# A change to a kernel

A Trainium2 kernel in Tile for eight cores. Each change is traced through the code before it is run; then its result is given, and at the end why.

## The inputs

From the reference program:

~~~python
kernel_name = 'mk_recurrent_d1_jaxref_r4_4f911b'
~~~

The reference program's inputs, by name, type and shape, before any split over the cores:

~~~text
L0_attn_X: bfloat16 [2, 2048, 512]
L0_attn_ln_g: bfloat16 [512]
L0_attn_ln_b: bfloat16 [512]
L0_attn_Wq: bfloat16 [512, 512]
L0_attn_bq: bfloat16 [512]
L0_attn_Wk: bfloat16 [512, 512]
L0_attn_bk: bfloat16 [512]
L0_attn_Wv: bfloat16 [512, 512]
L0_attn_bv: bfloat16 [512]
L0_attn_Wo: bfloat16 [512, 512]
L0_attn_bo: bfloat16 [512]
L0_ffn_w_fc: bfloat16 [1280, 512]
L0_ffn_w_proj: bfloat16 [512, 1280]
~~~

## The kernel

This version passes the check below.

~~~python
import math
import concourse.bass as bass
from concourse import mybir
from concourse.libnrt import TRN2_NUM_CORES_PER_NODE, PhysicalAddress
from concourse.masks import make_identity
from concourse.libnrt import get_dma_mask_from_physical, logical_to_physical_core_id
from concourse.kernels.custom_comms.operand import DstId, remote_transfer
AF = mybir.ActivationFunctionType
ALU = mybir.AluOpType
AX = mybir.AxisListType
F32 = mybir.dt.float32
BF16 = mybir.dt.bfloat16
PSUM = bass.MemoryType.PSUM
GROUP = [list(range(8))]
D = 512
H = 1280
EPS = 1e-5
SHIFT = 88.0
SHIFT0 = 60.0
DELTA = EPS * EPS / (1.0 + EPS)
RS_MIN = 1e-32
GUARD_ENG = mybir.ALL_ENGINES
NODE = TRN2_NUM_CORES_PER_NODE
PHASES = [
    (256, 512, [[0, 1], [2, 3], [4, 5], [6, 7], [9, 8], [10, 12, 11], [13, 14, 15]]),
    (128, 256, [[0, 1, 2, 3], [5, 4, 6, 7]]),
    (0, 128, [[1, 0, 2, 3]]),
]
def input_shard_spec():
    ax = ("core_b", "hbm")
    return {"L0_ffn_w_fc": (None, ax), "L0_ffn_w_proj": (ax, None)}
def _phys(lg, node_id_4):
    return logical_to_physical_core_id(lg, node_id_4, trn_type="TRN2")
def _phys_table():
    a = [_phys(i, 0) for i in range(NODE)]
    b = [_phys(i, 1) for i in range(NODE)]
    return a == b
def _arms(tc):
    same = _phys_table()
    return tc.SwitchCoreId([mybir.EngineType.Pool], n=NODE if same else 4 * NODE)
def _engines(ps, pds, per):
    masks = [get_dma_mask_from_physical(ps, pd) for pd in pds]
    taken, res = 0, [0] * len(pds)
    for i in sorted(range(len(pds)), key=lambda i: bin(masks[i]).count("1")):
        free = masks[i] & ~taken
        mine = [e for e in range(16) if free >> e & 1][:per]
        assert len(mine) == per
        res[i] = sum(1 << e for e in mine)
        taken |= res[i]
    return res
def _dst(pd):
    pa = PhysicalAddress.from_phys(pd)
    return DstId(rid=pa.rid, pnc=pa.pnc)
def kernel(tc, ins, outs):
    nc = tc.nc
    X = ins["L0_attn_X"]
    out = outs[0]
    pid = nc.partition_id()
    bb = pid // 4
    rr = pid % 4
    with (
        tc.manual_schedule(),
        tc.tile_pool(name="const", bufs=1) as cp,
        tc.tile_pool(name="big", bufs=1) as bp,
        tc.tile_pool(name="P", bufs=3) as Pp,
        tc.tile_pool(name="Pd", bufs=1) as Pd,
        tc.tile_pool(name="S", bufs=3, space=PSUM) as sp,
        tc.tile_pool(name="av", bufs=1, space=PSUM) as ap_,
        tc.tile_pool(name="misc", bufs=1, space=PSUM) as mp,
    ):
        pre_cm = tc.tile_pool(name="pre", bufs=1)
        pre = pre_cm.__enter__()
        xt = bp.tile([128, 4, D], BF16, name="xt")
        xv = X.rearrange("b (t p r) d -> p b r t d", r=4, p=128)
        for t in (0, 2):
            nc.sync.dma_start(
                out=xt[:, t : t + 2, :],
                in_=xv[:, bass.ds(bb, 1), bass.ds(rr, 1), t : t + 2, :].rearrange("p a c t d -> p (a c t) d"),
            )
        wk = pre.tile([128, 4, D], BF16, name="wk")
        wv = pre.tile([128, 4, D], BF16, name="wv")
        wq = pre.tile([128, 4, D], BF16, name="wq")
        wo = bp.tile([128, 4, D], BF16, name="wo")
        lng = cp.tile([128, 4], BF16, name="lng")
        lnb = cp.tile([128, 4], BF16, name="lnb")
        bq = cp.tile([128, 4], BF16, name="bq")
        bk = cp.tile([128, 4], BF16, name="bk")
        bvb = cp.tile([128, D], BF16, name="bvb")
        bob = cp.tile([128, D], BF16, name="bob")
        wfl = bp.tile([128, 2, 5, 128], BF16, name="wfl")
        wpl = bp.tile([128, 2, 128, 5], BF16, name="wpl")
        def wview(n):
            return ins[n].rearrange("(c p) n -> p c n", p=128)
        nc.sync.dma_start(out=wk[:], in_=wview("L0_attn_Wk"))
        nc.sync.dma_start(out=wv[:], in_=wview("L0_attn_Wv"))
        nc.sync.dma_start(out=bvb[:], in_=ins["L0_attn_bv"][:].partition_broadcast(128))
        nc.sync.dma_start(out=wq[:], in_=wview("L0_attn_Wq"))
        nc.sync.dma_start(out=wfl[:], in_=ins["L0_ffn_w_fc"].rearrange("(s p k) d -> p s k d", s=2, k=5))
        nc.sync.dma_start(
            out=wpl[:].rearrange("d s p k -> d (s p k)"), in_=ins["L0_ffn_w_proj"][:, :]
        )
        onesb = cp.tile([128, 512], BF16, name="onesb")
        nc.vector.memset(onesb[:], 1.0)
        warm = cp.tile([128, 1], F32, name="warm")
        nc.scalar.activation(warm[:], onesb[:, 0:1], AF.Sqrt)
        delta = cp.tile([128, 1], F32, name="delta")
        nc.vector.memset(delta[:], DELTA)
        ident = cp.tile([128, 128], BF16, name="ident")
        make_identity(nc, ident[:])
        with nc.allow_non_contiguous_dma(reason="small vectors"):
            for tl, n in ((lng, "L0_attn_ln_g"), (lnb, "L0_attn_ln_b"), (bk, "L0_attn_bk"), (bq, "L0_attn_bq")):
                nc.gpsimd.dma_start(out=tl[:], in_=ins[n].rearrange("(c p) -> p c", p=128))
        masks = cp.tile([128, 4, 32], BF16, name="masks")
        nc.gpsimd.memset(masks[:], 3.0e38)
        for rp in range(4):
            if rp > 0:
                nc.gpsimd.affine_select(
                    out=masks[32 * rp : 32 * rp + 32, 0:rp, :],
                    in_=masks[32 * rp : 32 * rp + 32, 0:rp, :],
                    pattern=[[0, rp], [1, 32]], compare_op=ALU.is_gt, fill=0.0, base=0, channel_multiplier=-1,
                )
            nc.gpsimd.affine_select(
                out=masks[32 * rp : 32 * rp + 32, rp:4, :],
                in_=masks[32 * rp : 32 * rp + 32, rp:4, :],
                pattern=[[0, 4 - rp], [1, 32]], compare_op=ALU.is_ge, fill=0.0, base=0, channel_multiplier=-1,
            )
        part = cp.tile([128, 2], F32, name="part")
        onesf = cp.tile([128, 128], F32, name="onesf")
        nc.gpsimd.memset(onesf[:], 1.0)
        nind = cp.tile([128, 128], BF16, name="nind")
        nc.gpsimd.memset(nind[:], 0.0)
        for h in range(4):
            nc.gpsimd.memset(nind[32 * h : 32 * h + 32, 32 * h : 32 * h + 32], -1.0)
        capr = cp.tile([128, 128], F32, name="capr")
        nc.gpsimd.memset(capr[:], 0.0)
        nc.gpsimd.memset(capr[:, 0:1], 1.0e30)
        nc.gpsimd.memset(capr[:, 1:2], 20.0)
        msk = cp.tile([128, 32], BF16, name="msk")
        XgT = pre.tile([128, 4, D], BF16, name="XgT")
        xnT = bp.tile([128, 4, D], BF16, name="xnT")
        xn = pre.tile([128, 4, D], BF16, name="xn")
        KS = pre.tile([128, 4, D], BF16, name="KS")
        VS = pre.tile([128, 4, 4, 4, 33], BF16, name="VS")
        QT = bp.tile([128, 4, D], BF16, name="QT")
        KA = bp.tile([128, 4, 4, D], BF16, name="KA")
        VA = bp.tile([128, 4, 4, 4, 4, 33], BF16, name="VA")
        nc.gpsimd.memset(VS[:].rearrange("p m t h d -> p (m t h) d")[:, :, 32:33], 1.0)
        gsm = cp.tile([128, 4], F32, name="gsm")
        lngf = cp.tile([128, 4], F32, name="lngf")
        lnbf = cp.tile([128, 4], F32, name="lnbf")
        bqf = cp.tile([128, 4], F32, name="bqf")
        bkf = cp.tile([128, 4], F32, name="bkf")
        wfS = bp.tile([128, 10, 128], BF16, name="wfS")
        wpS = bp.tile([128, 10, 128], BF16, name="wpS")
        tf = bp.tile([128, H], BF16, name="tf")
        tp_ = bp.tile([128, H], BF16, name="tp_")
        tg = bp.tile([128, H], BF16, name="tg")
        wfA = bp.tile([128, 4, 10, 128], BF16, name="wfA")
        wpA = bp.tile([128, 4, 10, 128], BF16, name="wpA")
        pall = cp.tile([128, 8, 2], F32, name="pall")
        mrow = cp.tile([128, 4, 128], BF16, name="mrow")
        wps = mp.tile([128, D], F32, name="wps", tag="m")
        def keep_warm(n):
            for _ in range(n):
                nc.tensor.matmul(wps[:], lhsT=onesb[:, 0:128], rhs=onesb[:], start=True, stop=True)
        keep_warm(20)
        st = cp.tile([128, 4, 6], F32, name="st")
        mv = cp.tile([128, 4, 2], F32, name="mv")
        t1 = cp.tile([128, 4], F32, name="t1")
        t2 = cp.tile([128, 4], F32, name="t2")
        aa = cp.tile([128, 4], F32, name="aa")
        nma = cp.tile([128, 4], F32, name="nma")
        def stats(t):
            nc.vector.bn_stats(out=st[:, t, :], in_=xt[:, t, :])
        def aggr(t):
            nc.vector.bn_aggr(out=mv[:, t, :], in_=st[:, t, :])
        def rstd(ts):
            nc.scalar.activation(aa[:, ts], mv[:, ts, 1], AF.Sqrt, bias=delta[:])
            nc.vector.reciprocal(aa[:, ts], aa[:, ts])
        def neg_ma(ts):
            nc.vector.scalar_tensor_tensor(
                out=nma[:, ts], in0=mv[:, ts, 0], scalar=-1.0, in1=aa[:, ts], op0=ALU.mult, op1=ALU.mult
            )
        def norm(t):
            nc.vector.tensor_scalar(
                out=xn[:, t, :], in0=xt[:, t, :], scalar1=mv[:, t, 0:1], scalar2=aa[:, t : t + 1],
                op0=ALU.subtract, op1=ALU.mult,
            )
        stats(0)
        stats(1)
        aggr(0)
        aggr(1)
        stats(2)
        rstd(slice(0, 2))
        neg_ma(slice(0, 2))
        nc.scalar.activation(xn[:, 0, :], xt[:, 0, :], AF.Identity, scale=aa[:, 0:1], bias=nma[:, 0:1])
        stats(3)
        aggr(2)
        aggr(3)
        nc.scalar.activation(aa[:, 2:4], mv[:, 2:4, 1], AF.Sqrt, bias=delta[:])
        norm(1)
        nc.vector.reciprocal(aa[:, 2:4], aa[:, 2:4])
        norm(2)
        norm(3)
        nc.scalar.activation(warm[:], onesb[:, 0:1], AF.Exp)
        tpa = sp.tile([128, 2, 512], BF16, name="S", tag="S")
        tpb = ap_.tile([128, 2, 512], BF16, name="av", tag="av")
        tps = [tpa[:, 0, :], tpa[:, 1, :], tpb[:, 0, :], tpb[:, 1, :]]
        for t in (0, 1, 2, 3):
            for c in (0, 2, 1, 3):
                nc.tensor.transpose(
                    tps[c][:, t * 128 : (t + 1) * 128], xn[:, t, c * 128 : (c + 1) * 128], ident[:]
                )
        keep_warm(2)
        nc.vector.tensor_scalar(
            out=lngf[:], in0=lng[:], scalar1=(1.0 + EPS) ** -0.5, scalar2=None, op0=ALU.mult
        )
        nc.vector.tensor_copy(lnbf[:], lnb[:])
        for c in range(4):
            pt = tps[c]
            if c < 2:
                nc.vector.tensor_scalar(
                    out=XgT[:, c, :], in0=pt, scalar1=lngf[:, c : c + 1], scalar2=lnbf[:, c : c + 1],
                    op0=ALU.mult, op1=ALU.add,
                )
            else:
                nc.scalar.activation(
                    XgT[:, c, :], pt, AF.Identity, scale=lngf[:, c : c + 1], bias=lnbf[:, c : c + 1]
                )
        nc.vector.tensor_copy(bkf[:], bk[:])
        nc.vector.tensor_copy(bqf[:], bq[:])
        for c in (2, 3, 0, 1):
            nc.scalar.copy(xnT[:, c, :], tps[c])
        nc.scalar.activation(
            tf[:, 0:640].rearrange("p (b d) -> p b d", d=64),
            wfl[:].rearrange("p s k d -> p (s k) d")[:, :, bass.ds(bb * 64, 64)], AF.Abs, accum_out=part[:, 0:1],
        )
        nc.scalar.activation(
            tp_[:, 0:640], wpl[:].rearrange("p s a k -> p (s a k)")[:, bass.ds(bb * 640, 640)], AF.Abs,
            accum_out=part[:, 1:2],
        )
        def k_proj(m, ps, act):
            for kc in (0, 2, 1, 3):
                nc.tensor.matmul(
                    ps, lhsT=wk[:, kc, m * 128 : (m + 1) * 128], rhs=XgT[:, kc, :],
                    start=(kc == 0), stop=(kc == 3),
                )
                yield 263
            if act:
                nc.scalar.activation(
                    KS[:, m, :].rearrange("p (q k) -> p k q", k=16), ps.rearrange("p (k q) -> p k q", q=32),
                    AF.Identity, bias=bkf[:, m : m + 1],
                )
            else:
                nc.vector.tensor_scalar(
                    out=KS[:, m, :].rearrange("p (q k) -> p k q", k=16),
                    in0=ps.rearrange("p (k q) -> p k q", q=32), scalar1=bkf[:, m : m + 1], scalar2=None, op0=ALU.add
                )
        def v_proj(m, ps):
            for t in range(4):
                for kc in range(4):
                    nc.tensor.matmul(
                        ps[:, 128 * t : 128 * t + 128], lhsT=XgT[:, kc, t * 128 : (t + 1) * 128],
                        rhs=wv[:, kc, 128 * m : 128 * m + 128], start=(kc == 0), stop=(kc == 3),
                    )
                    yield 66
            nc.vector.tensor_tensor(
                out=VS[:, m, :, :, 0:32], in0=ps.rearrange("p (t h d) -> p t h d", t=4, d=32),
                in1=bvb[:, 128 * m : 128 * m + 128].rearrange("p (h d) -> p h d", d=32).unsqueeze(1)
                .to_broadcast([128, 4, 4, 32]), op=ALU.add,
            )
        def q_proj(m, ps):
            for kc in range(4):
                nc.tensor.matmul(
                    ps, lhsT=wq[:, kc, m * 128 : (m + 1) * 128], rhs=XgT[:, kc, :],
                    start=(kc == 0), stop=(kc == 3),
                )
                yield 263
            nc.vector.tensor_scalar(
                out=QT[:, m, :], in0=ps, scalar1=bqf[:, m : m + 1], scalar2=1.0 / math.sqrt(32.0),
                op0=ALU.add, op1=ALU.mult,
            )
        pr_ = cp.tile([128, 4, 128], BF16, name="pr_")
        def send_kv(cc, m, k=True, v=True):
            for arm in _arms(tc):
                lg = arm.logical
                rank = lg % 4
                ps = arm.pa.phys
                pds = [_phys(lg - rank + i, arm.node_id_4) for i in range(4)]
                eng = _engines(ps, pds, 4)
                if k:
                    cc.remote_dma_fused([
                        remote_transfer(
                            dst_ids=[_dst(pd)], dma_engine_mask=e, remote_sem=cc.sems[m].sem,
                            src=KS[:, m, :], dst=KA[:, m, rank, :],
                        )
                        for pd, e in zip(pds, eng)
                    ])
                if not v:
                    continue
                cc.remote_dma_fused([
                    remote_transfer(
                        dst_ids=[_dst(pd)], dma_engine_mask=e, remote_sem=cc.sems[4 + m].sem,
                        src=VS[32 * a : 32 * a + 32, m].rearrange("p t h d -> p (t h d)"),
                        dst=VA[32 * rank : 32 * rank + 32, m, a].rearrange("p t h d -> p (t h d)"),
                    )
                    for pd, es in zip(pds, eng)
                    for a, e in enumerate(1 << n for n in range(16) if es >> n & 1)
                ])
            if k:
                cc.wait_inc(cc.sems[m], 16, acquire=[KA[:, m]])
            if v:
                cc.wait_inc(cc.sems[4 + m], 16, acquire=[VA[:, m]])
        END = -1.0
        def run(g):
            for _ in g:
                pass
        def wmisc(shape=[128, D], dt=F32):
            return mp.tile(shape, dt, name="mm", tag="m")
        mean = cp.tile([128, 2], F32, name="mean")
        thr = cp.tile([128, 2], F32, name="thr")
        nthr = cp.tile([128, 2], F32, name="nthr")
        def tern_gt(dst, src, c):
            nc.vector.tensor_scalar(out=dst[:], in0=src, scalar1=thr[:, c : c + 1], scalar2=None, op0=ALU.is_gt)
        def tern_lt(src, c):
            nc.vector.tensor_scalar(out=tg[:], in0=src, scalar1=nthr[:, c : c + 1], scalar2=None, op0=ALU.is_lt)
        def tern_sub(dst):
            nc.vector.tensor_tensor(out=dst[:], in0=dst[:], in1=tg[:], op=ALU.subtract)
        def mean_units(ptot):
            nc.tensor.matmul(ptot, lhsT=onesf[:], rhs=pall[:].rearrange("p r f -> p (r f)"), start=True, stop=True)
            nc.vector.tensor_reduce(out=mean[:], in_=ptot.rearrange("p (r f) -> p f r", f=2), op=ALU.add, axis=AX.X)
            nc.vector.tensor_scalar(
                out=mean[:], in0=mean[:], scalar1=1.0 / (H * D), scalar2=1e-5, op0=ALU.mult, op1=ALU.max
            )
            nc.vector.tensor_scalar(out=thr[:], in0=mean[:], scalar1=0.7, scalar2=None, op0=ALU.mult)
            nc.vector.tensor_scalar(out=nthr[:], in0=mean[:], scalar1=-0.7, scalar2=None, op0=ALU.mult)
        cc_cm = tc.collective(
            replica_groups=GROUP, alternate_barrier_sems=True,
            shared_outs=[KA[:], VA[:], pall[:], wfA[:], wpA[:]], sems=11,
        )
        cc = cc_cm.__enter__()
        tk0 = sp.tile([128, 2, 512], F32, name="S", tag="S")
        run(k_proj(0, tk0[:, 0, :], False))
        tv0 = sp.tile([128, 2, 512], F32, name="S", tag="S")
        run(v_proj(0, tv0[:, 0, :]))
        send_kv(cc, 0, v=False)
        send_kv(cc, 0, k=False)
        cc.remote_dma_broadcast_einops(pall[:], part[:], remote_sem=cc.sems[8], repeat="R p f -> S p R f")
        cc.wait_inc(cc.sems[8], 16, acquire=[pall[:]])
        tq = wmisc()
        run(q_proj(0, tq[:]))
        tk1 = ap_.tile([128, D], F32, name="av", tag="av")
        run(k_proj(1, tk1[:], True))
        tv1 = sp.tile([128, 2, 512], F32, name="S", tag="S")
        run(v_proj(1, tv1[:, 0, :]))
        send_kv(cc, 1)
        nc.vector.tensor_copy(msk[:], masks[:, bass.ds(rr, 1), :].rearrange("p a b -> p (a b)"))
        nc.vector.tensor_scalar(out=t1[:], in0=mv[:, :, 1], scalar1=DELTA, scalar2=None, op0=ALU.add)
        nc.vector.tensor_scalar(out=t2[:], in0=mv[:, :, 1], scalar1=EPS, scalar2=None, op0=ALU.add)
        nc.vector.reciprocal(t2[:], t2[:])
        nc.vector.tensor_tensor(out=t2[:], in0=t2[:], in1=t1[:], op=ALU.mult)
        steps = []
        for pi, (q0, q1, sl) in enumerate(PHASES):
            for m in range(4):
                for si, kbs in enumerate(sl):
                    pieces, runs, scol, pcol = [], [], 0, 0
                    for kb in kbs:
                        v0 = max(q0, 32 * kb)
                        j0 = v0 // 128
                        pad = v0 - 128 * j0
                        w = q1 - v0
                        if pad or not runs:
                            runs.append([scol, pcol + pad, 0])
                        pieces.append((kb, v0, w, scol, pcol, pad, j0))
                        runs[-1][2] += w
                        scol += w
                        pcol += pad + w
                    steps.append(dict(pi=pi, q0=q0, q1=q1, m=m, si=si, last=si == len(sl) - 1,
                                      first=si == 0, pieces=pieces, runs=runs, scol=scol, pcol=pcol,
                                      pads=tuple((p[4], p[5]) for p in pieces if p[5])))
        pad_tiles = {}
        def ptile(s):
            if not s["pads"]:
                return Pp.tile([128, 4, 512], BF16, name="P", tag="P")
            key = (s["pads"], s["pcol"], s["m"] % 2)
            if key not in pad_tiles:
                nm = "Pd%d" % len(pad_tiles)
                tl = Pd.tile([128, 4, s["pcol"]], BF16, name=nm, tag=nm, bufs=1)
                for pc, pad in s["pads"]:
                    nc.gpsimd.memset(tl[:, :, pc : pc + pad], 0.0)
                pad_tiles[key] = tl
            return pad_tiles[key]
        for s in steps:
            if s["pads"]:
                ptile(s)
        AVn = bp.tile([128, 4, D], BF16, name="AVn")
        rs = cp.tile([128, 4, 16], F32, name="rs")
        rc = cp.tile([128, 4, 16], F32, name="rc")
        L = {}
        def open_late():
            pre_cm.__exit__(None, None, None)
            L["cm"] = tc.tile_pool(name="late", bufs=1, reuse_waits="tile")
            late = L["late"] = L["cm"].__enter__()
            L["hT"] = late.tile([128, 10, D], BF16, name="hT")
            L["gt"] = late.tile([128, 4, D], F32, name="gt")
            L["avT"] = late.tile([128, 4, 4, 128], BF16, name="avT")
            L["res"] = late.tile([128, 4, D], BF16, name="res")
            L["rbuf"] = late.tile([128, 7, 4, D], BF16, name="rbuf")
        def send_w(src, dst, sem):
            for arm in _arms(tc):
                lg = arm.logical
                rank = lg % 4
                ps = arm.pa.phys
                pds = [_phys(lg - rank + i, arm.node_id_4) for i in range(4)]
                eng = _engines(ps, pds, 4)
                cc.remote_dma_fused([
                    remote_transfer(
                        dst_ids=[_dst(pd)], dma_engine_mask=e, remote_sem=cc.sems[sem].sem,
                        src=src[:].rearrange("p b h -> p (b h)"), dst=dst[:, rank].rearrange("p b h -> p (b h)"),
                    )
                    for pd, e in zip(pds, eng)
                ])
            cc.wait_inc(cc.sems[sem], 16, acquire=[dst[:]])
        def turn(blocks):
            pw = wmisc([128, 8, 128], BF16)
            for n, (src, _, _) in enumerate(blocks):
                nc.tensor.transpose(pw[:, n, :], src, ident[:])
                yield 66
            n0 = 0
            while n0 < len(blocks):
                n1 = n0
                while n1 < len(blocks) and blocks[n1][1] is blocks[n0][1]:
                    n1 += 1
                b0 = blocks[n0][2]
                nc.vector.tensor_copy(blocks[n0][1][:, b0 : b0 + n1 - n0, :], pw[:, n0:n1, :])
                n0 = n1
        def early_units():
            wf_ = wfl[:].rearrange("p s k d -> p (s k d)")
            wp_ = wpl[:].rearrange("d s p k -> d (s p k)")
            tpv = tp_[:].rearrange("d (s p k) -> d s k p", s=2, k=5)
            blocks = [(tf[:, 128 * b : 128 * b + 128], wfS, b) for b in range(10)]
            blocks += [(tpv[:, b // 5, b % 5, :], wpS, b) for b in range(10)]
            yield from q_proj(1, wmisc()[:])
            yield END
            yield from k_proj(2, wmisc()[:], False)
            send_kv(cc, 2, v=False)
            yield END
            mean_units(wmisc([128, 16])[:])
            yield from v_proj(2, wmisc()[:])
            send_kv(cc, 2, k=False)
            tern_gt(tf, wf_, 0)
            tern_lt(wf_, 0)
            tern_sub(tf)
            yield END
            yield from k_proj(3, wmisc()[:], False)
            send_kv(cc, 3, v=False)
            tern_gt(tp_, wp_, 1)
            tern_lt(wp_, 1)
            tern_sub(tp_)
            yield END
            yield from turn(blocks[:8])
            yield END
            yield from turn(blocks[8:16])
            send_w(wfS, wfA, 9)
            yield END
            yield from turn(blocks[16:])
            send_w(wpS, wpA, 10)
            yield END
            yield from v_proj(3, wmisc()[:])
            send_kv(cc, 3, k=False)
            yield END
            yield from q_proj(2, wmisc()[:])
            yield END
            yield from q_proj(3, wmisc()[:])
            nc.vector.tensor_tensor(
                out=pr_[:].rearrange("p m (k q) -> p m k q", q=32),
                in0=QT[:, :, 0:128].rearrange("p m (k q) -> p m k q", q=32),
                in1=KS[:].rearrange("p m (q k) -> p m k q", k=16)[:, :, 0:4, :], op=ALU.mult,
            )
            nc.vector.tensor_scalar(
                out=gsm[:], in0=t2[:], scalar1=mean[:, 0:1], scalar2=mean[:, 0:1], op0=ALU.mult, op1=ALU.mult
            )
            nc.vector.tensor_scalar(
                out=gsm[:], in0=gsm[:], scalar1=mean[:, 1:2], scalar2=0.5, op0=ALU.mult, op1=ALU.mult
            )
            yield END
            ps = wmisc()
            for m in range(4):
                nc.tensor.matmul(ps[:, 128 * m : 128 * m + 128], lhsT=nind[:], rhs=pr_[:, m, :], start=True, stop=True)
            nc.vector.tensor_tensor(
                out=mrow[:], in0=ps[:].rearrange("p (m t) -> p m t", m=4),
                in1=capr[:].unsqueeze(1).to_broadcast([128, 4, 128]), op=ALU.min,
            )
            nc.vector.memset(bob[0:1, 0:1], 0.0)
            nc.sync.dma_start(out=bob[:], in_=ins["L0_attn_bo"][:].partition_broadcast(128))
            nc.sync.dma_start(out=wo[:], in_=wview("L0_attn_Wo"))
            yield 220
            yield END
            cc_cm.__exit__(None, None, None)
            open_late()
        def open_results():
            L["cc_cm"] = tc.collective(
                replica_groups=GROUP, alternate_barrier_sems=True, shared_outs=[L["rbuf"][:]], sems=3
            )
            L["cc"] = L["cc_cm"].__enter__()
        def up_unit(b):
            hT = L["hT"]
            ph = wmisc()
            for c in range(4):
                nc.tensor.matmul(ph[:], lhsT=wfA[:, c, b, :], rhs=xnT[:, c, :], start=(c == 0), stop=(c == 3))
                yield 263
            rl = L["late"].tile([128, D], BF16, name="rl", tag="rl", bufs=2)
            nc.vector.tensor_scalar(out=rl[:], in0=ph[:], scalar1=0.0, scalar2=None, op0=ALU.max)
            nc.gpsimd.tensor_tensor(out=hT[:, b, :], in0=rl[:], in1=rl[:], op=ALU.mult)
            if b == 9:
                for r7 in range(7):
                    nc.gpsimd.memset(L["rbuf"][:, r7].bitcast(F32), 0.0)
                open_results()
            yield END
        gates = []
        def gate_tail():
            while gates:
                t, z = gates.pop()
                late, gt = L["late"], L["gt"]
                th = late.tile([128, D], F32, name="th", tag="th")
                nc.scalar.activation(th[:], z[:], AF.Tanh)
                nc.vector.scalar_tensor_tensor(
                    out=gt[:, t, :], in0=th[:], scalar=1.0, in1=z[:], op0=ALU.add, op1=ALU.mult
                )
                if t < 2:
                    continue
                gb = late.tile([128, D], F32, name="gb", tag="gb")
                nc.gpsimd.tensor_tensor(out=gb[:], in0=gt[:, t, :], in1=bob[:], op=ALU.mult)
                nc.gpsimd.tensor_tensor(out=xt[:, t, :], in0=gb[:], in1=xt[:, t, :], op=ALU.add)
        def down_unit(t):
            gate_tail()
            py = wmisc()
            for k in range(10):
                nc.tensor.matmul(
                    py[:], lhsT=L["hT"][:, k, t * 128 : (t + 1) * 128], rhs=wpA[:, :, k, :],
                    start=(k == 0), stop=(k == 9),
                )
                yield 263
            z = L["late"].tile([128, D], F32, name="z", tag="z")
            nc.vector.tensor_scalar(out=z[:], in0=py[:], scalar1=gsm[:, t : t + 1], scalar2=None, op0=ALU.mult)
            gates.append((t, z))
            yield END
        def down_tail():
            late, gt = L["late"], L["gt"]
            py = sp.tile([128, D], F32, name="S", tag="S")
            for k in range(10):
                nc.tensor.matmul(
                    py[:], lhsT=L["hT"][:, k, 0:128], rhs=wpA[:, :, k, :], start=(k == 0), stop=(k == 9)
                )
            th = late.tile([128, D], F32, name="th", tag="th")
            z = late.tile([128, D], F32, name="z", tag="z")
            nc.scalar.activation(th[:], py[:], AF.Tanh, scale=gsm[:, 0:1])
            nc.scalar.activation(z[:], py[:], AF.Identity, scale=gsm[:, 0:1])
            return th, z
        def add_bo(po):
            nc.tensor.matmul(po[:], lhsT=onesb[0:1, 0:128], rhs=bob[0:1, :], start=True, stop=False)
        def out_units(q0, q1, ph):
            late, gt, avT, res = (L[k] for k in ("late", "gt", "avT", "res"))
            t0, t1_ = q0 // 128, q1 // 128
            pa = wmisc([128, 2, 4, 128], BF16)
            for t in range(t0, t1_):
                for m in range(4):
                    nc.tensor.transpose(pa[:, t - t0, m, :], AVn[:, t, m * 128 : (m + 1) * 128], ident[:])
                    yield 66
            nc.vector.tensor_copy(avT[:, t0:t1_, :, :], pa[:, 0 : t1_ - t0])
            yield END
            gate_tail()
            for t in range(t0, t1_):
                po = wmisc()
                if t < 2:
                    add_bo(po)
                for m in range(4):
                    nc.tensor.matmul(
                        po[:], lhsT=avT[:, t, m, :], rhs=wo[:, m, :], start=(m == 0 and t > 1), stop=(m == 3)
                    )
                    yield 263
                u = late.tile([128, D], BF16, name="u", tag="u")
                nc.vector.tensor_tensor(out=u[:], in0=po[:], in1=gt[:, t, :], op=ALU.mult)
                nc.vector.tensor_tensor(out=res[:, t, :], in0=u[:], in1=xt[:, t, :], op=ALU.add)
                yield END
            L["done"] = t0
        def send_out(q0, q1, ph):
            res, rbuf, cc = (L[k] for k in ("res", "rbuf", "cc"))
            t0, t1_ = q0 // 128, q1 // 128
            for arm in _arms(tc):
                lg = arm.logical
                rank = lg % 8
                if rank == 0:
                    cc.wait_entry_barrier(synchronizes=[])
                    cc.wait_inc(cc.sems[ph], 7 * 8, acquire=[rbuf[:, :, t0:t1_, :]])
                else:
                    ps = arm.pa.phys
                    pd = _phys(lg - rank, arm.node_id_4)
                    (e,) = _engines(ps, [pd], 8)
                    cc.remote_dma_fused([
                        remote_transfer(
                            dst_ids=[_dst(pd)], dma_engine_mask=e, remote_sem=cc.sems[ph].sem,
                            src=res[:, t0:t1_, :].rearrange("p t d -> p (t d)"),
                            dst=rbuf[:, rank - 1, t0:t1_, :].rearrange("p t d -> p (t d)"),
                        )
                    ])
            ov = out.rearrange("b (t p r) d -> p b r t d", r=4, p=128)
            nc.sync.dma_start(out=ov[:, 0, 0, t0:t1_, :], in_=res[:, t0:t1_, :])
            for s in range(1, 8):
                nc.sync.dma_start(out=ov[:, s // 4, s % 4, t0:t1_, :], in_=rbuf[:, s - 1, t0:t1_, :])
        def emit_scores(s):
            s["P"] = ptile(s)
            b0 = s["pi"] == 2
            prs = [sp.tile([128, 2, 512], F32, name="S", tag="S") for _ in range(2)]
            for (kb, v0, w, sc, pc, pad, j0) in s["pieces"]:
                if b0:
                    for h in range(4):
                        nc.tensor.matmul(
                            prs[h // 2][:, h % 2, sc : sc + w], lhsT=onesb[32 * h : 32 * h + 1, 0:128],
                            rhs=mrow[32 * h : 32 * h + 1, s["m"], v0 : v0 + w],
                            start=True, stop=False, skip_group_check=True,
                        )
                for h in range(4):
                    nc.tensor.matmul(
                        prs[h // 2][:, h % 2, sc : sc + w],
                        lhsT=KAf[32 * h : 32 * h + 32, s["m"], bass.ds(kb, 128, step=16)],
                        rhs=QT[32 * h : 32 * h + 32, s["m"], v0 : v0 + w],
                        start=not b0, stop=True, skip_group_check=True,
                    )
            for hp in range(2):
                for (sc, pc, w) in s["runs"]:
                    nc.scalar.activation(
                        s["P"][:, 2 * hp : 2 * hp + 2, pc : pc + w], prs[hp][:, :, sc : sc + w], AF.Exp,
                        bias=-SHIFT0 if b0 else -SHIFT,
                    )
        def emit_masks(s):
            for (kb, v0, w, sc, pc, pad, j0) in s["pieces"]:
                if 32 * kb >= s["q0"]:
                    nc.vector.tensor_tensor(
                        out=s["P"][:, :, pc + pad : pc + pad + 32], in0=s["P"][:, :, pc + pad : pc + pad + 32],
                        in1=msk[:].unsqueeze(1).to_broadcast([128, 4, 32]), op=ALU.min,
                    )
        KAf = KA[:].rearrange("p m r i -> p m (r i)")
        state = {}
        VAh = VA[:]
        QD = nc.dram_tensor("qd", [512, 512], BF16)
        KD = nc.dram_tensor("kd", [512, 2048], BF16)
        def emit_av(s):
            nq = (s["q1"] - s["q0"]) // 128
            t0 = s["q0"] // 128
            if s["first"]:
                state["avt"] = ap_.tile([128, 512], F32, name="av", tag="av")
                state["av"] = state["avt"][:, 0 : nq * 132].rearrange("p (j h d) -> p j h d", j=nq, h=4)
                state["start"] = True
            av = state["av"]
            np_ = len(s["pieces"])
            for pn, (kb, v0, w, sc, pc, pad, j0) in enumerate(s["pieces"]):
                for j in range(j0, s["q1"] // 128):
                    off = pc + 128 * (j - j0)
                    for h in range(4):
                        nc.tensor.matmul(
                            av[:, j - t0, h, :], lhsT=s["P"][:, h, off : off + 128],
                            rhs=VA[:, s["m"], kb % 4, kb // 4, h, :],
                            start=state["start"], stop=(s["last"] and pn == np_ - 1),
                            skip_group_check=True,
                        )
                        state["start"] = False
            if s["last"]:
                m = s["m"]
                rsv = rs[:, t0 : t0 + nq, 4 * m : 4 * m + 4]
                rcv = rc[:, t0 : t0 + nq, 4 * m : 4 * m + 4]
                nc.vector.tensor_copy(rsv, av[:, :, :, 32])
                nc.vector.reciprocal(rcv, rsv)
                nc.vector.tensor_tensor(
                    out=AVn[:, t0 : t0 + nq, 128 * m : 128 * m + 128].rearrange("p j (h d) -> p j h d", d=32),
                    in0=av[:, :, :, 0:32], in1=rcv.unsqueeze(3).to_broadcast([128, nq, 4, 32]), op=ALU.mult,
                )
        def flag_rows(t0, t1_):
            n = (t1_ - t0) * 16
            ok = cp.tile([128, 48], F32, name="ok", tag="ok")
            bad = cp.tile([128, 1], F32, name="bad", tag="bad")
            nc.vector.tensor_tensor(
                out=ok[:, 0:n], in0=rs[:, t0:t1_, :].rearrange("p t h -> p (t h)"),
                in1=rc[:, t0:t1_, :].rearrange("p t h -> p (t h)"), op=ALU.min,
            )
            nc.vector.tensor_scalar(
                out=ok[:, 0:n], in0=ok[:, 0:n], scalar1=RS_MIN, scalar2=None, op0=ALU.is_lt, op1=ALU.add,
                accum_out=bad[:],
            )
            L["bad"] = bad
        def flag_sum():
            flg = L["flg"] = cp.tile([1, 1], F32, name="flg", tag="flg")
            pf = state["avt"][0:1, 500:501]
            nc.tensor.matmul(pf, lhsT=L["bad"][:], rhs=onesf[:, 0:1], start=True, stop=True)
            nc.vector.tensor_copy(flg[:], pf)
        def fallback(t0, t1_, o0):
            flg = L["flg"]
            reg = nc.values_load(flg[0:1, 0:1].bitcast(mybir.dt.int32), engines=GUARD_ENG,
                                 skip_runtime_bounds_check_because="only compared with zero")
            with tc.If(reg != 0):
                wa = wfA[:].rearrange("p r b h -> p (r b h)")
                mk = wa[:, 1536:2048].rearrange("p (a r q) -> p a r q", a=4, r=4)
                vs = wa[:, 3584:4112].rearrange("p (k d) -> p k d", k=16)
                Pf = Pp.tile([128, 4, 512], BF16, name="P", tag="P")
                PT = Pp.tile([128, 16, 128], BF16, name="P", tag="P")
                KQ = Pp.tile([128, 2048], BF16, name="P", tag="P")
                mx = cp.tile([128, 4], F32, name="mx", tag="mx")
                nm = cp.tile([128, 1], F32, name="nm", tag="nm")
                rcj = cp.tile([128, 1], F32, name="rcj", tag="rcj")
                pm = sp.tile([32, 128], BF16, name="S", tag="S")
                nc.tensor.transpose(pm[:], msk[:], ident[:])
                nc.vector.memset(wa[:, 0:1536], 3.0e38)
                nc.vector.memset(wa[:, 1536:3584], -3.0e38)
                for a in range(4):
                    nc.vector.tensor_scalar(
                        out=mk[32 * a : 32 * a + 32, a, :, :].rearrange("p r q -> p (r q)"), in0=pm[:],
                        scalar1=1.5e38, scalar2=2.0, op0=ALU.subtract, op1=ALU.mult,
                    )
                    if a:
                        nc.vector.memset(mk[32 * a : 32 * a + 32, 0:a], 3.0e38)
                nc.sync.dma_start(out=QD[:].rearrange("(m p) i -> p m i", p=128), in_=QT[:])
                nc.sync.dma_start(
                    out=KD[:].rearrange("(m p) i -> p m i", p=128), in_=KA[:].rearrange("p m r i -> p m (r i)")
                )
                with tc.For_i(16 * t0, 16 * t1_) as jj:
                    tj = jj // 16
                    hj = jj % 16
                    nc.sync.dma_start(
                        out=tf[0:32, 0:128],
                        in_=QD[bass.ds(32 * hj, 32), bass.ds(128 * tj, 128)],
                    )
                    nc.sync.dma_start(out=KQ[0:32, :], in_=KD[bass.ds(32 * hj, 32), :])
                    nc.vector.tensor_copy(
                        vs, VAh[:, bass.ds(hj // 4, 1), :, :, bass.ds(hj % 4, 1), :]
                        .rearrange("p m a t h d -> p (m h) t a d")[:, 0],
                    )
                    ss = [sp.tile([128, 2, 512], F32, name="S", tag="S") for _ in range(2)]
                    kv = KQ[0:32, :].rearrange("p (r q k) -> p k r q", r=4, k=16)
                    for c in range(4):
                        nc.tensor.matmul(
                            ss[c // 2][:, c % 2, :], lhsT=tf[0:32, 0:128], rhs=kv[:, 4 * c : 4 * c + 4],
                            start=True, stop=True,
                        )
                    for i in range(2):
                        nc.vector.tensor_tensor(
                            out=ss[i][:].rearrange("p b k -> p (b k)"), in0=ss[i][:].rearrange("p b k -> p (b k)"),
                            in1=wa[:, bass.ds(1536 + 1024 * i - 512 * tj, 1024)], op=ALU.min,
                        )
                        nc.vector.tensor_reduce(
                            out=mx[:, i : i + 1], in_=ss[i][:].rearrange("p b k -> p (b k)"), op=ALU.max, axis=AX.X,
                        )
                    nc.vector.tensor_tensor(out=nm[:], in0=mx[:, 0:1], in1=mx[:, 1:2], op=ALU.max)
                    nc.vector.tensor_scalar(out=nm[:], in0=nm[:], scalar1=-1.0, scalar2=None, op0=ALU.mult)
                    for i in range(2):
                        nc.scalar.activation(Pf[:, 2 * i : 2 * i + 2, :], ss[i][:], AF.Exp, bias=nm[:])
                    pt = sp.tile([128, 16, 128], BF16, name="S", tag="S")
                    for kb in range(16):
                        nc.tensor.transpose(
                            pt[:, kb, :], Pf[:, kb // 4, 128 * (kb % 4) : 128 * (kb % 4) + 128], ident[:]
                        )
                    nc.vector.tensor_copy(PT[:], pt[:])
                    pa = sp.tile([128, 33], F32, name="S", tag="S")
                    for kb in range(16):
                        nc.tensor.matmul(
                            pa[:], lhsT=PT[:, kb, :], rhs=vs[:, kb, :], start=(kb == 0), stop=(kb == 15)
                        )
                    nc.vector.reciprocal(rcj[:], pa[:, 32:33])
                    nc.vector.tensor_scalar(
                        out=AVn[:].rearrange("p t d -> p (t d)")[:, bass.ds(32 * jj, 32)], in0=pa[:, 0:32],
                        scalar1=rcj[:], scalar2=None, op0=ALU.mult,
                    )
                for t in range(o0, t1_):
                    po = sp.tile([128, D], F32, name="S", tag="S")
                    pb = sp.tile([128, 4, 128], BF16, name="S", tag="S")
                    for m in range(4):
                        nc.tensor.transpose(pb[:, m, :], AVn[:, t, m * 128 : (m + 1) * 128], ident[:])
                    nc.vector.tensor_copy(L["avT"][:, t], pb[:])
                    if t < 2:
                        add_bo(po)
                    for m in range(4):
                        nc.tensor.matmul(
                            po[:], lhsT=L["avT"][:, t, m, :], rhs=wo[:, m, :], start=(m == 0 and t > 1), stop=(m == 3)
                        )
                    nc.vector.tensor_tensor(out=L["gt"][:, t, :], in0=po[:], in1=L["gt"][:, t, :], op=ALU.mult)
                    nc.vector.tensor_tensor(out=L["res"][:, t, :], in0=L["gt"][:, t, :], in1=xt[:, t, :], op=ALU.add)
        queue = [early_units] + [lambda b=b: up_unit(b) for b in range(10)]
        queue += [lambda t=t: down_unit(t) for t in (2, 3, 1)]
        cur = [None]
        credit = [0.0]
        def next_cost():
            while True:
                if cur[0] is None:
                    if not queue:
                        return None
                    cur[0] = queue.pop(0)()
                c = next(cur[0], None)
                if c is not None:
                    return c
                cur[0] = None
        def do_misc(ns):
            credit[0] += ns
            while credit[0] > 0:
                c = next_cost()
                if c is None:
                    credit[0] = 0.0
                    return
                print("MISC", state.get("n"), c, len(queue), round(credit[0]))
                if c == END:
                    credit[0] = min(credit[0], 0.0)
                    return
                credit[0] -= c
        def drain_misc():
            while next_cost() is not None:
                pass
        EXTRA = 300
        nA = 28
        nB = 36
        emit_scores(steps[0])
        for n, s in enumerate(steps):
            if n == nB + 1:
                flag_sum()
            state["n"] = n
            if n >= 1:
                emit_av(steps[n - 1])
            nx = steps[min(n + 1, len(steps) - 1)]
            if n + 1 < len(steps):
                emit_scores(nx)
            emit_masks(s)
            if n == nA:
                queue.insert(max(len(queue) - 1, 0), lambda: out_units(256, 512, 0))
            if n == nB:
                flag_rows(1, 4)
            if n == nB + 1:
                fallback(1, 4, 2)
                assert L["done"] == 2
                send_out(256, 512, 0)
                queue.append(lambda: out_units(128, 256, 1))
            t_act = sum(2 * (2 * r[2] / 1.2 + 51) for r in nx["runs"])
            t_pe = 216 + sum(p[2] for p in nx["pieces"]) / 2.4 * (2 if nx["pi"] == 2 else 1)
            t_pe += 25 * 4 * sum((s["q1"] - 128 * p[6]) // 128 for p in s["pieces"])
            do_misc(t_act - t_pe + EXTRA)
        drain_misc()
        assert L["done"] == 1
        avT = L["avT"]
        pa = sp.tile([128, 4, 128], BF16, name="S", tag="S")
        for m in range(3):
            nc.tensor.transpose(pa[:, m, :], AVn[:, 0, m * 128 : (m + 1) * 128], ident[:])
        nc.vector.tensor_copy(avT[:, 0, 0:3, :], pa[:, 0:3, :])
        send_out(128, 256, 1)
        th, z = down_tail()
        emit_av(steps[-1])
        po = sp.tile([128, D], F32, name="S", tag="S")
        add_bo(po)
        for m in range(3):
            nc.tensor.matmul(po[:], lhsT=avT[:, 0, m, :], rhs=wo[:, m, :], start=False, stop=False)
        pb = wmisc([128, 128], BF16)
        nc.tensor.transpose(pb[:], AVn[:, 0, 384:512], ident[:])
        nc.vector.tensor_copy(avT[:, 0, 3, :], pb[:])
        nc.tensor.matmul(po[:], lhsT=avT[:, 0, 3, :], rhs=wo[:, 3, :], start=False, stop=True)
        nc.vector.scalar_tensor_tensor(
            out=L["gt"][:, 0, :], in0=th[:], scalar=1.0, in1=z[:], op0=ALU.add, op1=ALU.mult
        )
        flag_rows(0, 1)
        flag_sum()
        u = L["late"].tile([128, D], BF16, name="u", tag="u")
        nc.vector.tensor_tensor(out=u[:], in0=po[:], in1=L["gt"][:, 0, :], op=ALU.mult)
        nc.vector.tensor_tensor(out=L["res"][:, 0, :], in0=u[:], in1=xt[:, 0, :], op=ALU.add)
        fallback(0, 1, 0)
        send_out(0, 128, 2)
        L["cc_cm"].__exit__(None, None, None)
        L["cm"].__exit__(None, None, None)
~~~

## The check

Each version is built for the chip and then run in the instruction-level simulator with its race detector on. The run must end, and the outputs must be finite and agree with the reference within bounds. A version can fail by a data race, a semaphore race, a deadlock, NaN or inf, wrong values, a read of memory that it has not written, or a refusal by the build. The simulator fills memory that was never written with NaN and refuses most reads of bytes that still belong to an earlier tile. Tile gives a tile its slot at its first write; tiles of one tag take their slots in the order in which the code first writes them, while other ready work may be reordered; a deadlock over slots is found when the kernel is built. The race detector takes semaphore waits and drains, with what follows from them, as order. Queue order serves between TensorE's matmuls and transposes, except in the row-tile case below; on another engine it does not order a compute instruction's write after an earlier compute instruction's read, whatever the distance. It also counts as data races, when nothing orders them, two engines on one PSUM bank and 32-partition quadrant, reads included; two matmuls from different row tiles of one tiling mode into one bank and quadrant; and two Pool instructions in which different Q7 cores both read or both write the same 16 partitions, the cores being counted from each operand's start partition. A wait on an engine's compute instruction covers its earlier compute instructions. Most reads of SBUF or PSUM bytes last written under another tensor's name are refused, padding included.

## Change 1, to the kernel above

~~~diff
--- before.py
+++ after.py
@@ -518,12 +518,16 @@
                 open_results()
             yield END
         gates = []
-        def gate_tail():
+        def gate_act():
+            for g in gates:
+                if g[2] is None:
+                    g[2] = L["late"].tile([128, D], F32, name="th", tag="th")
+                    nc.scalar.activation(g[2][:], g[1][:], AF.Tanh)
+        def gate_dve():
+            gate_act()
             while gates:
-                t, z = gates.pop()
+                t, z, th = gates.pop()
                 late, gt = L["late"], L["gt"]
-                th = late.tile([128, D], F32, name="th", tag="th")
-                nc.scalar.activation(th[:], z[:], AF.Tanh)
                 nc.vector.scalar_tensor_tensor(
                     out=gt[:, t, :], in0=th[:], scalar=1.0, in1=z[:], op0=ALU.add, op1=ALU.mult
                 )
@@ -533,9 +537,11 @@
                 nc.gpsimd.tensor_tensor(out=gb[:], in0=gt[:, t, :], in1=bob[:], op=ALU.mult)
                 nc.gpsimd.tensor_tensor(out=xt[:, t, :], in0=gb[:], in1=xt[:, t, :], op=ALU.add)
         def down_unit(t):
-            gate_tail()
+            gate_act()
             py = wmisc()
             for k in range(10):
+                if k == 6:
+                    gate_dve()
                 nc.tensor.matmul(
                     py[:], lhsT=L["hT"][:, k, t * 128 : (t + 1) * 128], rhs=wpA[:, :, k, :],
                     start=(k == 0), stop=(k == 9),
@@ -543,7 +549,7 @@
                 yield 263
             z = L["late"].tile([128, D], F32, name="z", tag="z")
             nc.vector.tensor_scalar(out=z[:], in0=py[:], scalar1=gsm[:, t : t + 1], scalar2=None, op0=ALU.mult)
-            gates.append((t, z))
+            gates.append([t, z, None])
             yield END
         def down_tail():
             late, gt = L["late"], L["gt"]
@@ -562,6 +568,7 @@
         def out_units(q0, q1, ph):
             late, gt, avT, res = (L[k] for k in ("late", "gt", "avT", "res"))
             t0, t1_ = q0 // 128, q1 // 128
+            gate_act()
             pa = wmisc([128, 2, 4, 128], BF16)
             for t in range(t0, t1_):
                 for m in range(4):
@@ -569,7 +576,7 @@
                     yield 66
             nc.vector.tensor_copy(avT[:, t0:t1_, :, :], pa[:, 0 : t1_ - t0])
             yield END
-            gate_tail()
+            gate_dve()
             for t in range(t0, t1_):
                 po = wmisc()
                 if t < 2:
@@ -582,8 +589,9 @@
                 u = late.tile([128, D], BF16, name="u", tag="u")
                 nc.vector.tensor_tensor(out=u[:], in0=po[:], in1=gt[:, t, :], op=ALU.mult)
                 nc.vector.tensor_tensor(out=res[:, t, :], in0=u[:], in1=xt[:, t, :], op=ALU.add)
+                if t == t1_ - 1:
+                    L["done"] = t0
                 yield END
-            L["done"] = t0
         def send_out(q0, q1, ph):
             res, rbuf, cc = (L[k] for k in ("res", "rbuf", "cc"))
             t0, t1_ = q0 // 128, q1 // 128
@@ -817,7 +825,7 @@
         nB = 36
         emit_scores(steps[0])
         for n, s in enumerate(steps):
-            if n == nB + 1:
+            if n in (nA + 1, nB + 1):
                 flag_sum()
             state["n"] = n
             if n >= 1:
@@ -828,12 +836,15 @@
             emit_masks(s)
             if n == nA:
                 queue.insert(max(len(queue) - 1, 0), lambda: out_units(256, 512, 0))
+                flag_rows(2, 4)
+            if n == nA + 6:
+                assert L["done"] == 2
+                fallback(2, 4, 2)
+                send_out(256, 512, 0)
             if n == nB:
-                flag_rows(1, 4)
+                flag_rows(1, 2)
             if n == nB + 1:
-                fallback(1, 4, 2)
-                assert L["done"] == 2
-                send_out(256, 512, 0)
+                fallback(1, 2, 2)
                 queue.append(lambda: out_units(128, 256, 1))
             t_act = sum(2 * (2 * r[2] / 1.2 + 51) for r in nx["runs"])
             t_pe = 216 + sum(p[2] for p in nx["pieces"]) / 2.4 * (2 if nx["pi"] == 2 else 1)
~~~

### Trace

1. Hunks in order.
 - `gate_tail` splits into `gate_act` (Tanh into `th`, tag "th", one slot) and `gate_dve` (DVE and Pool part).
 - `down_unit` calls `gate_act` first and `gate_dve` at `k == 6`; the gate entry becomes the list `[t, z, None]`.
 - `out_units` calls `gate_act` before its transposes and `gate_dve` after the first END. `L["done"] = t0` moves ahead of the last `yield END`.
 - `flag_sum` runs at n = 29 and 37 (tags "flg", "bad", PSUM column 500 of the av tile).
 - `flag_rows(2, 4)` comes at n = 28; the assert, `fallback(2, 4, 2)` and `send_out(256, 512, 0)` at n = 34 (tags P and S, `wfA`, `tf`, `gt`, `res`).
 - `flag_rows(1, 2)` comes at 36 and `fallback(1, 2, 2)` at 37.

2. Do the one-slot "th" and "z" tags survive the split? `down_unit(2)` starts with no gates and ends by writing z(2). `down_unit(3)` writes th(2), reads both at k = 6, and only after k = 9 writes z(3). `out_units(256, 512)` writes th(3) at its start and pops it after the END. `down_unit(1)` finds an empty list; its z(1) is consumed by `out_units(128, 256)`. `down_tail` comes after that. Every new first write follows the last read of its predecessor in code order, so the single slots rotate. `gate_dve` also calls `gate_act` first, so `th` is never None.

3. Step numbering. Phase 0 has 4 x 7 = 28 steps (0..27), phase 1 has 4 x 2 = 8 (28..35), phase 2 has 4 (36..39). `emit_av(steps[27])` runs at n = 28 ahead of `flag_rows(2, 4)`, so rs and rc of tiles 2 and 3 are written for all four m. The width is 2 x 16 = 32, inside the 48 of `ok`. `flag_rows(1, 2)` at n = 36 follows `emit_av(steps[35])`, width 16.

4. Does the flag matmul disturb an open accumulation group? At n = 29 `flag_sum` precedes `emit_av(steps[28])`, so `state["avt"]` is the tile of step 27. It uses 2 x 132 = 264 columns and is closed. The Trainium skill's PSUM page says `first_mm` clears bits and not data, over the bank on the written quadrants; the finished sums remain, and no further matmul joins that group. Column 500 is written before it is read. The next av tile is first written afterwards. The same holds at n = 37 with 132 columns used. `flg` from n = 29 is read by the fallback at 34, before its replacement at 37.

5. Does the assert hold at n = 34? Only `do_misc` of n = 0..33 precedes it. Credits for phase 0 are mostly 1280 per step; the step with nx = [13,14,15] gives 946 - 796 + 300 = 450, the one after it about 1380. A 1052 ns unit finishes in a normal step, and the 450 step leaves one unfinished.
 - Units 1..5 end at n = 0..4, the sixth at n = 6, the eleventh at n = 11.
 - `up_unit(0)` ends at n = 13, `up_unit(5)` at 18, `up_unit(6)` at 20, `up_unit(9)` at 23.
 - `down_unit(2)`: five yields at n = 24, five at 25, END at 26.
 - `down_unit(3)`: six at 27 (credit -198), three at 28 (924 - 198 = 726), the tenth and END at 29.

6. At n = 28 the queue holds only `down_unit(1)`, so the insert at index 0 puts `out_units` ahead of it. The transposes (528) end at n = 30 with credit 924. Tile t = 2 (1052) ends at n = 31 with 1280. Tile t = 3 makes four yields at n = 32 (924 down to -128). At n = 33 it resumes, writes `res`, sets `L["done"] = 2` and yields END. So the assert holds, by one step.

7. Is `wfA` still needed when the fallback at n = 34 overwrites it? All `up_unit`s are past by n = 23, and the matmuls of `down_unit(1)` read `hT` and `wpA` only. `tf` is long consumed by `turn`. `open_results` ran after `up_unit(9)`, so `rbuf` and `cc` exist for `send_out`. `range(2, 2)` in `fallback(1, 2, 2)` is empty; it only repairs AVn of tile 1, which `out_units(128, 256)` reads later.

8. Do the fallback's P tiles find slots? `Pp` has `bufs=3`, and the fallback takes three of tag P: `Pf`, `PT`, `KQ`, all declared outside the `For_i` and accessed in its body. If these are held for the loop, all three slots are needed.
 - Old place, n = 37: live steps are 37 and 38, both phase 2 with kbs [1,0,2,3]. kb = 1 has v0 = 32, pad 32, so `s["pads"]` is non-empty and `ptile` returns a `Pd` tile. No P slot is held.
 - New place, n = 34: step 34 is phase 1, m = 3, si = 0, kbs [0,1,2,3]. Each v0 = max(128, 32 kb) = 128, pad 0. `if not s["pads"]` holds, so it takes `Pp.tile(..., tag="P")`. Step 35 is [5,4,6,7], padded, in `Pd`.

9. Is step 34's P released before the fallback? Its scores were written by `emit_scores` at n = 33 and masked by `emit_masks(s)` at n = 34. Its last reader is `emit_av(steps[34])`, called at n = 35, after the whole `tc.If` of n = 34. Steps 30 and 32 have been read by then, so two slots are free.

10. First writes in the loop body: `KQ` by DMA, `Pf` by Exp, `PT` by `tensor_copy(PT[:], pt[:])`. KQ and Pf take the two free slots. PT needs the third, held by step 34, whose reader stands behind the If. Under `tc.manual_schedule()` the If keeps its place in the written order, so that reader cannot move ahead of it. This is a cycle, met at build whether or not the branch is taken at run time.

11. Could KQ's slot serve PT within the body, as KQ's last read (score matmuls) precedes PT's write? The tiles are declared outside the loop and every trip writes them again; if their release lies behind the loop, it could not. The builder's release placement is not printed, which leaves some doubt.

12. PSUM tag S at n = 34: step 35's two tiles are already read by the emitted Exp instructions, so `pm`, `ss`, `pt`, `pa` can rotate. A mid-flight `py` is in the misc bank, which the fallback does not touch. No conflict arises here.

13. Weighing: gates, flags, pacing and sends close. The remaining fault is the fourth demand on the three-slot tag P at n = 34, a slot deadlock at build on every schedule if the three tiles are held over the loop. Forecast: the build reports a deadlock; the doubt is a release within the loop body.

Verdict before the run: it deadlocks (chance of passing: 22 in 100).

### Result

The version deadlocked.

~~~text
concourse.bass_interp.DeadlockException: Deadlock detected!
Tile P_7025 (needed by I-7022, BassTileConditionalBlock from kernel.py::708) is waiting for a slot of tag 'P' (without tag= or offset=, a tile's tag is its name) of pool 'P' (bufs=3); only 1 of that tag's slots is held (by P_6944), but this control-flow block can't start until as many are free as its body uses.
If the tiles on a line above must be live at the same time, raise bufs= for their tag or give some of them another tag.
Core 0, ins I-7134, BassTileSwitchBlock from kernel.py::598 deadlocked waiting for instruction I-7133, InstTensorTensor from kernel.py::793 to complete in instruction I-7134
Core 0, ins I-7134, BassTileSwitchBlock from kernel.py::598 deadlocked waiting for instruction I-7120, InstTensorTensor from kernel.py::793 to complete in instruction I-7134
Core 0, ins I-7134, BassTileSwitchBlock from kernel.py::598 deadlocked waiting for instruction I-7022, BassTileConditionalBlock from kernel.py::708 to start in instruction I-7134
Core 0, ins I-7711, InstDMACopy from kernel.py::616 deadlocked waiting for instruction I-7120, InstTensorTensor from kernel.py::793 to complete in instruction I-7711
Core 0, ins I-7711, InstDMACopy from kernel.py::616 deadlocked waiting for instruction I-7133, InstTensorTensor from kernel.py::793 to complete in instruction I-7711
Core 0, ins I-7711, InstDMACopy from kernel.py::616 deadlocked waiting for instruction I-7022, BassTileConditionalBlock from kernel.py::708 to start in instruction I-7711
Core 0, ins I-7712, InstDMACopy from kernel.py::618 deadlocked waiting for instruction I-7410, InstRemoteWaitInc from kernel.py::603 to complete in instruction I-7712
Core 0, ins I-7712, InstDMACopy from kernel.py::618 deadlocked waiting for instruction I-7259, InstRemoteWaitInc from kernel.py::603 to complete in instruction I-7712
Core 0, ins I-7712, InstDMACopy from concourse/kerne
~~~

## Trying a fix

Steps 8 to 10 found this: P_7025 is a body tile of the block at line 708, and P_6944, the one slot held, is step 34's, read by `emit_av` only at n = 35. The message demands every slot before the block starts, settling step 11's doubt. The repair places the block after that reader.

~~~diff
--- before.py
+++ after.py
@@ -838,5 +838,5 @@
                 queue.insert(max(len(queue) - 1, 0), lambda: out_units(256, 512, 0))
                 flag_rows(2, 4)
-            if n == nA + 6:
+            if n == nA + 7:
                 assert L["done"] == 2
                 fallback(2, 4, 2)
~~~

At n = 35 `emit_av(steps[34])` precedes the block; steps 35 and 36 are padded and live in `Pd`, so all three P slots can come free. The flag stays valid until 37 and the assert gains a step. New is that the av group of steps 34 and 35 and `py` of `down_unit(1)` are open across the If, in banks it does not touch. A third fallback may hide a register or ordering fault; passing is still likelier. Chance of passing: 80 in 100.

The patched version passed the check.

The run confirms that with the block at n = 35 the build completes and the check passes; the patched version was not run on a chip. The patch cures the fault. It gives up one step of the change's advance: fallback and send stand at n = 35 rather than 34, still before 37. The message does not name the step of P_6944; by the printed code, step 34's tile is the only one of tag P written before the block at n = 34 and read after it. Own tags for the body's tiles would be another place only with more SBUF space than this kernel leaves.

## Why change 1 failed

The rule that decides the case stands in the message: a control-flow block "can't start until as many are free as its body uses". `fallback` opens `tc.If(reg != 0)` over `Pf`, `PT` and `KQ`, so it needs all 3 slots of `Pp`, whatever branch is taken at run time.

The old call, at n = 37, met only padded steps 37 and 38, whose tiles live in `Pd`. That protected the same `fallback` lines.

On a chip. The build stops while the instructions are being ordered, so no program exists and nothing reaches a chip.

The trace in hindsight. The forecast was right, and by the real cause. Steps 8 and 9 hold and decided it.

Step 10 is right about the cycle but false in its mechanism: "KQ and Pf take the two free slots. PT needs the third". The message says that the whole block cannot start until all three slots are free, so no tile of the body takes one first. That also settles step 11's doubt about a release within the loop, because the demand is counted for the body as a whole.

Step 12 is false in "A mid-flight `py` is in the misc bank": `down_unit(3)` ended at n = 29, and `down_unit(1)` starts only in the `do_misc` of n = 34, after `fallback`. In the patched version, with the call at n = 35, such a `py` is indeed open.

Step 9 is false in "masked by `emit_masks(s)` at n = 34": for kbs [0, 1, 2, 3] the test `32 * kb >= s["q0"]` compares at most 96 with 128, so that call emits nothing for step 34; the last reader is still `emit_av(steps[34])`. The message's count of one held slot bears out step 9's two free ones.

To carry over. When a conditional block that allocates pool tiles is added or moved, count the slots of each tag that its body uses against the tiles of that tag whose last reader is emitted after the block. Do this for the exact step, since a tile may come from another pool there.
